# A change to a kernel

A Trainium2 kernel in raw Bass. Each change is traced through the code before it is run; then its result is given, and at the end why.

## The inputs

From the reference program:

~~~python
kernel_name = 'mk_gps_d1_gnn_r8_3ffd64'
~~~

The reference program's inputs, by name, type and shape:

~~~text
x: float32 [6250, 256]
src: int32 [106250]
dst: int32 [106250]
edge_weight: float32 [106250]
L0_gnn_weight: float32 [256, 256]
L0_mix_Wqkv: float32 [1536, 256]
L0_mix_Wout: float32 [256, 512]
L0_mix_bout: float32 [256]
L0_ffn_gate_w: float32 [256, 16]
L0_ffn_gate_b: float32 [16]
L0_ffn_w1: float32 [16, 256, 512]
L0_ffn_b1: float32 [16, 512]
L0_ffn_w2: float32 [16, 512, 256]
L0_ffn_b2: float32 [16, 256]
L0_ffn_gamma: float32 [256]
L0_ffn_beta: float32 [256]
~~~

## The kernel

This version passes the check below. Parts that the changes do not touch are left out, as marked.

~~~python
from contextlib import ExitStack
import concourse.bass as bass
from concourse import mybir
F32 = mybir.dt.float32
I32 = mybir.dt.int32
U32 = mybir.dt.uint32
ALU = mybir.AluOpType
ACT = mybir.ActivationFunctionType
AX = mybir.AxisListType
P = 128
N = 6250
D = 256
KD = D // P
CH = 7
NC = 7
NT = NC * CH
NP = NT * P
PADDED = NP - N
HEADS, DH = 8, 64
# ... lines 20 to 23 left out
GT = 3
WIN = 4
W = P // WIN
BT = GT * WIN
TILES = -(-EDGES // P)
NB = -(-TILES // BT)
NG = NB * WIN
ET = NB * BT
# ... lines 32 to 34 left out
E, F = 16, 512
FC = F // P
TS = 128
W1ROW = KD * F + FC
W2ROW = FC * D
W2BROW = W2ROW + D
PT = (0, 14, 26, 35, 42, NT)
NPART = len(PT) - 1
MOST = max(b - a for a, b in zip(PT, PT[1:]))
ROWS_OF = [min(N, PT[p + 1] * P) - PT[p] * P for p in range(NPART)]
NPOS = [(2 * n + E * (TS - 1)) // TS for n in ROWS_OF]
SURE = [-(-2 * n // TS) for n in ROWS_OF]
POS0 = [sum(NPOS[:p]) for p in range(NPART + 1)]
NPOSITIONS = POS0[NPART]
PART = [max(p for p in range(NPART) if PT[p] <= q) for q in range(NT)]
# ... lines 50 to 59 stand in the diff
def complete(q):
# ... lines 61 to 130 stand in the diff
MIXES = [w[1] for w in ORDER if w[0] == "mix"]
GATES = [w[1] for w in ORDER if w[0] == "gate"]
FINS = [w[1] for w in ORDER if w[0] == "fin1"]
MIX_AT = {q: n for n, q in enumerate(q for g in MIXES for q in range(*GROUPS[g]))}
GATE_AT = {q: n for n, q in enumerate(q for g in GATES for q in range(*GROUPS[g]))}
_AT = {w[:2]: n for n, w in enumerate(ORDER)}
GATES_BEFORE = [sum(b - a for o, (a, b) in enumerate(GROUPS) if _AT["gate", o] < _AT["mix", g]) for g in range(len(GROUPS))]
MIXES_BEFORE = [sum(b - a for o, (a, b) in enumerate(GROUPS) if _AT["mix", o] < _AT["gate", g]) for g in range(len(GROUPS))]
FIN_AT = {q: n for n, q in enumerate(q for f in FINS for q in range(*FIN[f]))}
assert MIXES == GATES == list(range(len(GROUPS)))
assert [w[1:] for w in ORDER if w[0] == "moe"] == [(p, j) for p in range(NPART) for j in range(NPOS[p])]
assert sorted(FIN_AT) == list(range(NT)) and FINS == [w[1] for w in ORDER if w[0] == "fin2"]
assert [w[1] for s in POOL_AFTER for w in s if w[0] == "pick"] == FINS
assert [w[1] for s in POOL_AFTER for w in s if w[0] == "scatter"] == list(range(NPART))
TURNS = [("kv", q) for q in range(NT)]
for _w in ORDER:
    if _w[0] in ("mix", "gate"):
        TURNS += [(_w[0], q) for q in range(*GROUPS[_w[1]])]
    if _w[0] == "rank":
# ... lines 150 to 161 stand in the diff
    return sum(g % XB == s for g in range(POS0[p + 1]))
def gps_layer(nc, x, src, dst, first_dst, edge_w, gnn_w, wkv, wq, wout, bout, gate_w, gate_b,
              w1b, w2b, gamma, beta, out):
    table = nc.dram_tensor("normed_rows", (NP, D), F32, kind="Internal").ap()
    xs = [nc.dram_tensor(f"rows_by_slot{i}", (XROWS[i], D), F32, kind="Internal").ap() for i in range(2)]
    ys = [nc.dram_tensor(f"results_by_slot{i}", (NPOS[i] * TS + (2 * P if i == NPART - 1 else 0), D), F32, kind="Internal").ap() for i in range(NPART)]
    with ExitStack() as ctx:
        def sb(name, shape, dt=F32):
            return ctx.enter_context(nc.sbuf_tensor(name, shape, dt))
        def sem(name):
            return ctx.enter_context(nc.semaphore(name))
        def sems(name, n):
            return [sem(f"{name}{i}") for i in range(n)]
        X2 = sb("X2", [P, NT, D])
        aggT = sb("aggT", [P, KD, NP])
        ring = sb("ring", [P, 2 * BT, D])
        S = [sb(f"S{i}", [P, BT, W]) for i in range(2)]
# ... lines 179 to 181 left out
        gnn_sb = sb("gnn_sb", [P, KD, D])
        M = sb("M", [P, KD, D])
        KV_ROOM = KD * 2 * INNER + 2 * NJ * D + NJ * P + 3 * 2 * INNER
        MOE_ROOM = WB * (W1ROW + W2BROW) + 2 * (FC * TS + KD * TS) + XB * D
        room = sb("room", [P, max(KV_ROOM, MOE_ROOM)])
        def carve(space):
            at = [0]
            def take(*shape):
                n = 1
                for k in shape:
                    n *= k
                at[0] += n
                assert at[0] <= space.shape[1]
                piece = space[:, at[0] - n:at[0]]
                return piece if len(shape) == 1 else piece.rearrange("p (a b) -> p a b", a=shape[0])
            return take
        take = carve(room[:, :])
        wkv_sb = take(KD, 2 * INNER)
        wq_sb = take(NJ, D)
        wout_sb = take(NJ, D)
        bd = take(NJ, P)
        sq = take(2 * INNER)
        T1 = sq.rearrange("p (a b) -> p a b", a=NJ)
        ks = [take(INNER) for _ in range(2)]
        vs = [take(INNER) for _ in range(2)]
        take = carve(room[:, :])
        w1_sb = [take(W1ROW) for _ in range(WB)]
        w2_sb = [take(W2BROW) for _ in range(WB)]
        hT = [take(FC, TS) for _ in range(2)]
# ... lines 211 to 227 stand in the diff
        upper = sb("upper", [P, P])
        gate_sb = sb("gate_sb", [P, KD, 96])
        bout_b = sb("bout_b", [P, D])
        gamma_b = sb("gamma_b", [P, D])
        beta_b = sb("beta_b", [P, D])
        gb_b = sb("gb_b", [P, E])
        logits = sb("logits", [P, MG, E])
        top8 = sb("top8", [P, MG, 8])
        top8_i = sb("top8_i", [P, MG, 8], U32)
        top = sb("top", [P, 2, NT])
        bn = sb("bn", [P, CH, 6])
        mv = sb("mv", [P, NT, 2])
        rstd = sb("rstd", [P, NT])
        nmr = sb("nmr", [P, NT])
        f_bn = sb("f_bn", [P, FG, 6])
        f_mv = sb("f_mv", [P, FG, 2])
        f_r = sb("f_r", [P, FG])
# ... lines 245 to 248 left out
        slot_f = sb("slot_f", [P, 2, NT])
        prob = sb("prob", [P, 2, NT])
        slot_i = sb("slot_i", [P, 2, NT], I32)
        etab = sb("etab", [1, NPOSITIONS], I32)
        taken = sb("taken", [1, NPOSITIONS], I32)
        fresh = sb("fresh", [1, NPOSITIONS], I32)
        small = sb("small", [P, 144])
# ... lines 256 to 265 stand in the diff
        base_b = flat[:, 2 * NG + NB:2 * NG + 2 * NB]
        ahead_w = flat[:, 2 * NG + 2 * NB:3 * NG + 2 * NB]
        gen_room = ring[:, GT:, :].rearrange("p a d -> p (a d)")
        iota_gen = gen_room[:, 0:GW]
# ... lines 270 to 274 left out
        rps = [ps[:, 2, i * E * MOST:(i + 1) * E * MOST] for i in range(2)]
# ... lines 276 to 280 left out
        xgps = ps[:, 6, 0:KD * TS]
# ... lines 282 to 287 left out
        x_in = sems("x_in", NC + 1)
# ... lines 289 to 298 left out
        gen_gathered = sems("gen_gathered", GT)
# ... lines 300 to 303 left out
        gathered = sems("gathered", 2)
# ... lines 305 to 320 left out
        k_scaled = sem("k_scaled")
        dots_done = sem("dots_done")
        bd_done = sem("bd_done")
        t1_done = sem("t1_done")
# ... lines 325 to 331 stand in the diff
        y_bn = sem("y_bn")
        y_stats = sem("y_stats")
        y_std = sem("y_std")
        y_recip = sem("y_recip")
        y_rstd = sem("y_rstd")
        y_normed = sem("y_normed")
        gated = sem("gated")
        logit_done = sem("logit_done")
        exp_in = sem("exp_in")
        exp_done = sem("exp_done")
# ... lines 342 to 348 stand in the diff
        w1_in = sems("w1_in", WB)
        w2_in = sems("w2_in", WB)
        l1_done = sem("l1_done")
        relu_done = sem("relu_done")
# ... lines 353 to 360 stand in the diff
        f_stats = sem("f_stats")
        f_std = sem("f_std")
# ... lines 363 to 369 stand in the diff
        def after_turn_used(eng, n):
            m = n - 2
            while m >= 0 and TURNS[m][0] == "rank":
                m -= 2
            if m >= 0:
                kind, q = TURNS[m]
                if kind == "kv":
                    eng.wait_ge(kv_done, q + 1)
                elif kind == "mix":
                    eng.wait_ge(mixed, MIX_AT[q] + 1)
                else:
                    eng.wait_ge(gated, GATE_AT[q] + 1)
        def where_taken(eng, p, j, work, done):
            g = POS0[p] + j
            if j < SURE[p]:
                work()
                return
            some = eng.value_load(taken[0:1, g:g + 1], min_val=0, max_val=1)
            with eng.If(some > 0):
                work()
# ... lines 390 to 392 left out
        def run(stages, slot):
            for stage in SLOTS[slot]:
                if stage[0] in stages:
                    stages[stage[0]](*stage[1:])
# ... lines 397 to 405 left out
        def _(sp):
            sp.dma_start(X2[:, 0:2, :], rows_of(x, 0, 2)).then_inc(x_in[0], 16)
            sp.dma_start(X2[:, 2:CH, :], rows_of(x, 2, CH - 2)).then_inc(x_in[NC], 16)
            for o, i in TABLES:
                sp.dma_start(o, i).then_inc(tables_in, 16)
            for c in range(1, NC):
                sp.dma_start(X2[:, c * CH:(c + 1) * CH, :], rows_of(x, c * CH, CH)).then_inc(x_in[c], 16)
            for o, i in CONSTS:
                sp.dma_start(o, i).then_inc(consts_in, 16)
            for c in range(NC):
                sp.wait_ge(normed, ACT_ROWS * (c + 1))
                sp.wait_ge(dve_normed, c + 1)
                sp.dma_start(rows_of(table, c * CH, CH), X2[:, c * CH:(c + 1) * CH, :]).then_inc(table_out, 16)
            for o, i in LATER:
                sp.dma_start(o, i).then_inc(later_in, 16)
            sp.wait_ge(table_out, 16 * NC)
            sp.wait_ge(flag_ready, 1)
            bad = sp.value_load(flag[0:1, 0:1], min_val=0, max_val=P)
            with sp.If(bad > 0):
                with sp.Fori(0, NG) as g:
                    sp.wait_ge(gen_done, g * NW + 1)
                    sp.dma_start(idx_gen[:, :], src[:, bass.ds(g * GT, GT)]).then_inc(gen_idx_in, 16)
            def load_rows(p, j):
                if j < NPOS[p]:
                    g = POS0[p] + j
                    after(sp, xg_turned, g - XB + 1)
                    sp.dma_start(xg[g % XB], xs[p % 2][j * TS:(j + 1) * TS, :]).then_inc(xg_in[g % XB], 16)
            def load_weights(p, j):
                if j >= NPOS[p]:
                    return
                g, s = POS0[p] + j, (POS0[p] + j) % WB
                def load():
                    e = sp.value_load(etab[0:1, g:g + 1], min_val=0, max_val=E - 1)
                    after(sp, relu_done, g - WB + 1)
                    sp.dma_start(w1_sb[s], w1b[bass.ds(e, 1)].rearrange("a p w -> (a p) w")).then_inc(w1_in[s], 16)
                    after(sp, y_done, g - WB + 1)
                    sp.dma_start(w2_sb[s], w2b[bass.ds(e, 1)].rearrange("a p w -> (a p) w")).then_inc(w2_in[s], 16)
# ... lines 443 to 445 left out
                new = sp.value_load(fresh[0:1, g:g + 1], min_val=0, max_val=1)
                with sp.If(new > 0):
                    load()
                with sp.Else():
                    sp.wait_ge(w1_in[s], 16 * (g // WB))
                    sp.sem_inc(w1_in[s], 16)
                    sp.wait_ge(w2_in[s], 16 * (g // WB))
                    sp.sem_inc(w2_in[s], 16)
            def moe(p, j):
# ... lines 455 to 462 stand in the diff
                    load_rows(p, 2)
                load_rows(p, j + 3)
                load_weights(p, j + 2)
            def store(f):
# ... lines 467 to 475 stand in the diff
            pool.memset(ones[:], 1.0).then_inc(pool_consts, 1)
            pool.memset(eps_t[:], EPS).then_inc(pool_consts, 1)
            pool.memset(aggT[:, :, :], 0.0).then_inc(pool_consts, 1)
            pool.memset(bd, 0.0).then_inc(pool_consts, 1)
            pool.memset(zeros, 0.0).then_inc(pool_consts, 1)
# ... lines 481 to 489 left out
            ends = [b for b in range(1, NB) if begun(b) != begun(b - 1)] + [NB]
# ... lines 491 to 496 left out
            with pool.If(bad > 0):
                with pool.Fori(0, NG) as g:
                    pool.wait_ge(gen_idx_in, 16 * (g + 1))
                    pool.sem_inc(pool_past)
                    for t in range(GT):
                        pool.indirect_dma_start(
                            out=ring[:, t, :], out_offset=None, in_=table,
                            in_offset=bass.IndirectOffsetOnAxis(ap=idx_gen[:, t:t + 1], axis=0),
                        ).then_inc(gen_gathered[t], 16)
                pool.wait_ge(gen_done, NG * NW + 1)
            def scatter(p):
                pool.wait_ge(slots_done, p + 1)
                pool.wait_ge(y_normed, GATE_AT[PT[p + 1] - 1] + 1)
                if p == 0:
                    pool.wait_ge(zero_out, 16 * 3)
# ... lines 512 to 529 stand in the diff
                        pool.indirect_dma_start(
                            out=pk[i][k][:, n, :], out_offset=None, in_=ys[p],
                            in_offset=bass.IndirectOffsetOnAxis(ap=slot_i[:, k, q:q + 1], axis=0),
                        ).then_inc(picked[i], 16)
            pool.wait_ge(consts_in, 16 * len(CONSTS))
            for b in range(NB):
                after(pool, batch_done, b - 1)
                for m in range(min(BT, TILES - b * BT)):
                    pool.indirect_dma_start(
                        out=ring[:, b % 2 * BT + m, :], out_offset=None, in_=table,
                        in_offset=bass.IndirectOffsetOnAxis(ap=src_sb[:, b * BT + m:b * BT + m + 1], axis=0),
                    ).then_inc(gathered[b % 2], 16)
                for stage in POOL_AFTER[b]:
                    {"scatter": scatter, "pick": pick}[stage[0]](stage[1])
            for stage in POOL_AFTER[NB]:
                {"scatter": scatter, "pick": pick}[stage[0]](stage[1])
        @block.scalar
        def _(act):
            act.wait_ge(pool_consts, 2)
            for c in range(NC):
                act.wait_ge(stats_done, c + 1)
                act.activation(rstd[:, c * CH:(c + 1) * CH], mv[:, c * CH:(c + 1) * CH, 1], ACT.Sqrt,
                               bias=eps_t[:]).then_inc(std_done, 1)
                act.wait_ge(rstd_done, c + 1)
                for q in range(c * CH, c * CH + ACT_ROWS):
                    act.activation(X2[:, q, :], X2[:, q, :], ACT.Identity, bias=nmr[:, q:q + 1],
                                   scale=rstd[:, q:q + 1]).then_inc(normed, 1)
# ... lines 557 to 562 left out
            def zero_rows(t, rows):
                act.dma_start(t.rearrange("(p a) d -> p a d", p=P),
                              zeros.unsqueeze(1).to_broadcast([P, rows // P, D])).then_inc(zero_out, 16)
            def root(q):
                act.wait_ge(kv_var_done, q + 1)
                act.activation(kv_var[q % 2][:, :], kv_var[q % 2][:, :], ACT.Sqrt, bias=eps_t[:],
                               scale=1.0 / DH).then_inc(kv_std_done, 1)
            def kv(q):
                if q == 0:
                    copy_turned("kv", 0)
                if q + 1 < NT:
                    copy_turned("kv", q + 1)
# ... lines 575 to 577 left out
                after(act, kv_var_done, q)
                act.activation(sq, wide[q % 2], ACT.Square).then_inc(kv_squared, 1)
                after(act, dots_done, q - 1)
# ... lines 581 to 583 left out
                if q == 10:
                    zero_rows(ys[NPART - 1][DUMMY:, :], 2 * P)
            def mid(_):
                root(NT - 1)
                act.wait_ge(t1_done, 1)
                act.copy(T1, wide[0].rearrange("p (j d) -> p j d", j=NJ)).then_inc(t1_copied, 1)
# ... lines 590 to 607 stand in the diff
                    if q + 1 < b:
                        row(q + 1)
                    copy_turned("gate", q)
            def rank(p):
                nt = PT[p + 1] - PT[p]
                act.wait_ge(exp_in, p + 1)
                p1 = prob[:, 1, PT[p]:PT[p + 1]]
                act.activation(p1, p1, ACT.Exp).then_inc(exp_done, 1)
                act.wait_ge(turned, TURN_AT["rank", p] + 1)
                act.copy(before_me[:, 0:E * nt], rps[0][:, 0:E * nt])
                act.copy(tot[:, 0:E * nt], rps[1][:, 0:E * nt]).then_inc(turn_copied, 1)
            def xg_copy(g):
                act.wait_ge(xg_turned, g + 1)
                after(act, l1_done, g - 1)
                act.copy(xgT[g % 2], xgps.rearrange("p (k t) -> p k t", k=KD)).then_inc(xg_copied, 1)
# ... lines 623 to 626 left out
            def moe(p, j):
# ... lines 628 to 631 left out
                if j + 1 < NPOS[p]:
                    xg_copy(g + 1)
                def relu():
                    act.wait_ge(l1_done, g + 1)
                    after(act, l2_done, g - 1)
                    for f in range(FC):
                        r = act.activation(hT[s][:, f, :], hps[:, f * TS:(f + 1) * TS], ACT.Relu,
                                           bias=w1_sb[g % WB][:, KD * F + f:KD * F + f + 1])
                    r.then_inc(relu_done, 1)
                where_taken(act, p, j, relu, relu_done)
                if j:
# ... lines 643 to 654 stand in the diff
                act.activation(f_r[:, 0:n], f_mv[:, 0:n, 1], ACT.Sqrt, bias=eps_t[:]).then_inc(f_std, 1)
            for b in range(NB + 1):
                if b < NB:
# ... lines 658 to 665 stand in the diff
                for j in range(CH):
                    if j == 0:
                        dve.wait_ge(x_in[c], 16)
                    if c == 0 and j == 2:
                        dve.wait_ge(x_in[NC], 16)
                    dve.bn_stats(bn[:, j, :], X2[:, c * CH + j, :])
# ... lines 672 to 675 left out
            def scale_chunk(c):
                cols = slice(c * CH, (c + 1) * CH)
                dve.wait_ge(std_done, c + 1)
                dve.reciprocal(rstd[:, cols], rstd[:, cols])
                dve.drain()
                dve.scalar_tensor_tensor(out=nmr[:, cols], in0=mv[:, cols, 0], scalar=-1.0, in1=rstd[:, cols],
                                         op0=ALU.mult, op1=ALU.mult)
                dve.drain().then_inc(rstd_done, 1)
                for q in range(c * CH + ACT_ROWS, (c + 1) * CH):
                    ins = dve.tensor_scalar(X2[:, q, :], X2[:, q, :], rstd[:, q:q + 1], nmr[:, q:q + 1],
                                            ALU.mult, ALU.add)
# ... lines 687 to 760 left out
            def select(b):
                cols = slice(b * BT, (b + 1) * BT)
                after(dve, batch_done, b - 1)
                dve.tensor_tensor(S[b % 2][:, :, :], iota[:, 0:W].unsqueeze(1).to_broadcast([P, BT, W]),
                                  dstrel[:, cols].unsqueeze(2).to_broadcast([P, BT, W]), ALU.is_equal).then_inc(compared, 1)
# ... lines 766 to 768 left out
                dve.tensor_tensor(S[b % 2][:, :, :], S[b % 2][:, :, :],
                                  ew[:, cols].unsqueeze(2).to_broadcast([P, BT, W]), ALU.mult).then_inc(selected, 1)
            def add(b):
                start = dve.value_load(base_i[0:1, b:b + 1], min_val=0, max_val=NP - P)
                dve.wait_ge(placed_done, b + 1)
                after(dve, agg_added, b)
                win = aggT[:, :, bass.ds(start, P)]
                dve.tensor_tensor(win, win, placed[b % 2].rearrange("p (k n) -> p k n", k=KD), ALU.add).then_inc(agg_added, 1)
            def scale_k(q):
# ... lines 778 to 780 left out
                dve.tensor_tensor(kv_s[:, :], kv_r[:, 0:HEADS], kv_r[:, HEADS:], ALU.mult).then_inc(kv_s_done, 1)
                dve.wait_ge(kv_s_done, q + 1)
                after(dve, dots_done, q - 1)
                dve.tensor_tensor(ks[q % 2].rearrange("p (h d) -> p h d", d=DH),
                                  wide[q % 2][:, 0:INNER].rearrange("p (h d) -> p h d", d=DH),
                                  kv_s[:, :].unsqueeze(2).to_broadcast([P, HEADS, DH]), ALU.mult).then_inc(k_scaled, 1)
            def kv(q):
# ... lines 788 to 790 left out
                dve.tensor_reduce(kv_var[q % 2][:, :], sq.rearrange("p (h d) -> p h d", d=DH), AX.X,
                                  ALU.add).then_inc(kv_var_done, 1)
            def mid(_):
                scale_k(NT - 1)
                dve.wait_ge(dots_done, NT)
                for a in range(2):
                    half = slice(a * DH, (a + 1) * DH)
                    dve.tensor_scalar(bd[half, :, half], dotps[half, :, half], 1.0 / N, None, ALU.mult).then_inc(bd_done, 1)
                dve.wait_ge(later_in, 16 * len(LATER))
# ... lines 800 to 811 stand in the diff
                        biased(q + 1)
                    dve.wait_ge(mixed, MIX_AT[q] + 1)
                    dve.wait_ge(x_biased, MIX_AT[q] + 1)
                    dve.tensor_tensor(X2[:, q, :], X2[:, q, :], lps[MIX_AT[q] % 2], ALU.add).then_inc(x2_done, 1)
                    if q > a:
                        stats(q - 1)
                stats(b - 1)
                dve.wait_ge(y_bn, MIX_AT[b - 1] + 1)
# ... lines 820 to 825 stand in the diff
                dve.reciprocal(rstd[:, a:b], rstd[:, a:b]).then_inc(y_recip, 1)
                dve.wait_ge(y_recip, g + 1)
                dve.scalar_tensor_tensor(out=nmr[:, a:b], in0=mv[:, a:b, 0], scalar=-1.0, in1=rstd[:, a:b],
                                         op0=ALU.mult, op1=ALU.mult).then_inc(y_rstd, 1)
                for q in range(a, b):
                    dve.wait_ge(gated, GATE_AT[q] + 1)
                    dve.tensor_tensor(logits[:, q - a, :], gps[GATE_AT[q] % 2][:, 0:E], gb_b[:, :], ALU.add).then_inc(logit_done, 1)
                dve.drain()
                for i in range(b - a):
                    dve.max(out=top8[:, i, :], in_=logits[:, i, :])
                dve.drain()
                for i in range(b - a):
                    dve.max_index(out=top8_i[:, i, :], in_max=top8[:, i, :], in_values=logits[:, i, :])
                dve.drain()
                dve.tensor_copy(top[:, :, a:b], top8[:, 0:b - a, 0:2].rearrange("p j k -> p k j"))
                dve.tensor_copy(slot_f[:, :, a:b], top8_i[:, 0:b - a, 0:2].rearrange("p j k -> p k j"))
                dve.drain()
            def views(p):
                nt = PT[p + 1] - PT[p]
                return nt, slice(PT[p], PT[p + 1]), [t[:, 0:E * nt] for t in (H1, H2, Hs, before_me, scan, tot)]
            def rank(p):
                nt, cols, (h1, h2, hs, _, _, _) = views(p)
                dve.tensor_tensor(prob[:, 1, cols], top[:, 1, cols], top[:, 0, cols], ALU.subtract).then_inc(exp_in, 1)
                for k, h in enumerate((h1, h2)):
                    dve.tensor_tensor(h.rearrange("p (e i) -> p e i", e=E), iota[:, 0:E].unsqueeze(2).to_broadcast([P, E, nt]),
# ... lines 851 to 861 left out
                dve.tensor_tensor(hs, h1, h2, ALU.add).then_inc(hot_done, 1)
            def slots(p):
# ... lines 864 to 866 left out
                dve.wait_ge(turn_copied, TURN_AT["rank", p] + 1)
# ... lines 868 to 897 left out
                same = Hs[0:1, 64:64 + npos - WB]
# ... lines 899 to 914 left out
                if p == NPART - 1:
# ... lines 916 to 921 left out
                    for k in range(2):
                        dve.tensor_tensor(small[:, 134 + k:135 + k], small[:, 132 + k:133 + k], pad, ALU.mult)
                    dve.drain()
                    for k in range(2):
                        dve.tensor_tensor(slot_f[:, k, NT - 1:NT], slot_f[:, k, NT - 1:NT], small[:, 134 + k:135 + k], ALU.add)
# ... lines 927 to 929 left out
                dve.tensor_scalar(prob[:, 0, cols], prob[:, 1, cols], 1.0, None, ALU.add)
                dve.drain().then_inc(slots_done, 1)
                dve.reciprocal(prob[:, 0, cols], prob[:, 0, cols])
                dve.drain()
                dve.tensor_tensor(prob[:, 1, cols], prob[:, 1, cols], prob[:, 0, cols], ALU.mult)
            def moe_y(p, j):
# ... lines 936 to 938 left out
                after(dve, ys_out[s], 16 * (g // 2))
                dve.tensor_tensor(yo[s], ops, w2_sb[g % WB][:, W2ROW:], ALU.add).then_inc(y_done, 1)
            def moe(p, j):
                if j:
                    moe_y(p, j - 1)
                if j + 1 == NPOS[p]:
                    moe_y(p, j)
# ... lines 946 to 961 stand in the diff
                for n in range(b - a):
                    dve.wait_ge(f_bn_done, n0 + n + 1)
                    agg = dve.bn_aggr(f_mv[:, n, :], f_bn[:, n, :])
                agg.then_inc(f_stats, 1)
            def fin2(f):
                a, b = FIN[f]
# ... lines 968 to 984 stand in the diff
                if b + 1 < NB:
                    select(b + 1)
                if b:
                    add(b - 1)
                run({"kv": kv, "mid": mid, "mix": mix, "gate": gate, "rank": rank, "slots": slots, "moe": moe,
                     "fin1": fin1, "fin2": fin2}, b)
        @block.tensor
        def _(pe):
            def edges(b):
                pe.wait_ge(selected, b + 1)
                pe.wait_ge(gathered[b % 2], 16 * sum(min(BT, TILES - o * BT) for o in range(b % 2, b + 1, 2)))
                after(pe, agg_added, b - 1)
                for t in range(GT):
                    for w in range(WIN):
                        m = w * GT + t
                        mm = pe.matmul(acc[b % 2][w * W:(w + 1) * W, :], S[b % 2][:, m, :], ring[:, b % 2 * BT + m, :],
# ... lines 1001 to 1003 left out
            def place(b):
                pe.wait_ge(acc_copied, b + 1)
                pe.wait_ge(pm_ready, b + 1)
                for k in range(KD):
# ... lines 1008 to 1010 left out
            def turn(kind, q, rows):
                n = TURN_AT[kind, q]
                after(pe, turn_copied, n)
                for k in range(KD):
                    mm = pe.transpose(tps[:, k * P:(k + 1) * P], rows[:, k * P:(k + 1) * P], ident[:])
                mm.then_inc(turned, 1)
# ... lines 1017 to 1033 left out
            def kv(q):
# ... lines 1035 to 1041 left out
            def mid(_):
# ... lines 1043 to 1050 left out
                for k in range(KD):
# ... lines 1052 to 1056 left out
            def mix(g):
                a, b = GROUPS[g]
                turn("mix", a, X2[:, a, :])
                for q in range(a, b):
                    if q + 1 < b:
                        turn("mix", q + 1, X2[:, q + 1, :])
                    n, t = MIX_AT[q], TURN_AT["mix", q]
                    pe.wait_ge(turn_copied, t + 1)
                    pe.wait_ge(agg_added, complete(q))
                    after(pe, x2_done, n - 1)
                    after(pe, logit_done, GATES_BEFORE[g])
                    for k in range(KD):
                        pe.matmul(lps[n % 2], tT[t % 2][:, k * P:(k + 1) * P], M[:, k, :], start=(k == 0), stop=False)
                    for k in range(KD):
                        mm = pe.matmul(lps[n % 2], aggT[:, k, q * P:(q + 1) * P], gnn_sb[:, k, :], start=False, stop=(k == KD - 1))
                    mm.then_inc(mixed, 1)
            def gate(g):
# ... lines 1074 to 1080 stand in the diff
                        turn_y(q + 1)
                    n, t = GATE_AT[q], TURN_AT["gate", q]
                    pe.wait_ge(turn_copied, t + 1)
                    after(pe, logit_done, n - 1)
                    after(pe, x2_done, MIXES_BEFORE[g])
                    for k in range(KD):
                        mm = pe.matmul(gps[n % 2], tT[t % 2][:, k * P:(k + 1) * P], gate_sb[:, k, :],
                                       start=(k == 0), stop=(k == KD - 1))
                    mm.then_inc(gated, 1)
            def rank(p):
                nt = PT[p + 1] - PT[p]
                pe.wait_ge(hot_done, p + 1)
                after(pe, turn_copied, TURN_AT["rank", p])
                for k, by in enumerate((upper, ones)):
                    mm = pe.matmul(rps[k][:, 0:E * nt], by[:, :], Hs[:, 0:E * nt], start=True, stop=True, skip_group_check=True)
                mm.then_inc(turned, 1)
            def xg_turn(g):
                pe.wait_ge(xg_in[g % XB], 16 * (g // XB + 1))
                after(pe, xg_copied, g)
                for k in range(KD):
# ... lines 1101 to 1124 left out
            def moe(p, j):
# ... lines 1126 to 1207 left out
~~~

## The check

Each version is built for the chip and then run in the instruction-level simulator with its race detector on. The run must end, and the outputs must be finite and agree with the reference within bounds. A version can fail by a data race, a semaphore race, a deadlock, NaN or inf, wrong values, a read of memory that it has not written, or a refusal by the build. The simulator fills memory that was never written with NaN and refuses most reads of bytes that still belong to an earlier tile.

## Change 1, to the kernel above

~~~diff
--- before.py
+++ after.py
@@ -50,10 +50,12 @@
 XROWS = [max(NPOS[i::2]) * TS + 2 * P for i in range(2)]
 DUMMY = NPOS[-1] * TS
 WB = 3
+XA = 6
 XB = 4
-MG = 5
+MG = 2
 GROUPS = [(a + i, min(a + i + MG, b)) for a, b in zip(PT, PT[1:]) for i in range(0, b - a, MG)]
 FG = 4
+FB = 3
 FIN = [(a + i, min(a + i + FG, b)) for a, b in zip(PT, PT[1:]) for i in range(0, b - a, FG)]
 FIN_OF = [[f for f in range(len(FIN)) if PART[FIN[f][0]] == p] for p in range(NPART)]
 SLACK = 6
@@ -61,70 +63,84 @@
     return min(NB, -(-(EDGES * P * (q + 1) + N * P * SLACK) // (N * P * BT)))
 def begun(b):
     return sum(complete(q) <= b for q in range(NT))
-KV_SLOTS = 20
-ROOM = 12.8
-EXPERT = 4.5
+GATHER, EDGES_PE, KV_PE, MID_PE, MIX_PE, GATE_PE, TAKEN_PE, LEFT_PE = 1.254, 2.1, 5.0, 11.0, 2.1, 1.0, 3.75, 1.5
+LAG = 3.0
 def plan():
     slots = [[] for _ in range(NB + 1)]
     pool = [[] for _ in range(NB + 1)]
-    for q in range(NT):
-        slots[q * KV_SLOTS // NT].append(("kv", q))
-    slots[KV_SLOTS - 1].append(("mid", 0))
-    mixed, gated, ready = 0, 0, {}
-    tiles = []
-    def gate(work, g, b):
-        work.append(("gate", g))
-        if GROUPS[g][1] in PT:
-            p = PART[GROUPS[g][0]]
-            work += [("rank", p), ("slots", p)]
-            ready[p] = b + 4
-            pool[min(b + 2, NB)].append(("scatter", p))
-            tiles.extend((p, j) for j in range(NPOS[p]))
-    for b in range(KV_SLOTS, NB):
-        room = ROOM
-        work = slots[b]
-        while gated < mixed:
-            gate(work, gated, b)
-            room -= 0.66 * (GROUPS[gated][1] - GROUPS[gated][0])
-            gated += 1
-        while mixed < len(GROUPS) and complete(GROUPS[mixed][1] - 1) <= b and room > 0:
-            work.append(("mix", mixed))
-            room -= 1.95 * (GROUPS[mixed][1] - GROUPS[mixed][0])
-            mixed += 1
-        while tiles and ready[tiles[0][0]] <= b and room > 0:
-            p, j = tiles.pop(0)
-            work.append(("moe", p, j))
-            room -= EXPERT if j < SURE[p] + 8 else 1.5
+    kvs = list(range(NT))
+    mixes, gates, routes = list(range(len(GROUPS))), [], []
+    tiles, ready = [], {}
+    landed, now = 0.0, 0.0
+    todo, begun_fins = list(range(len(FIN))), []
+    def emit(work, b, part_ready):
+        if routes:
+            what, p = routes.pop(0)
+            work.append((what, p))
+            if what == "slots":
+                ready[p] = b + 4
+                pool[min(b + 3, NB)].append(("scatter", p))
+                tiles.extend((p, j) for j in range(NPOS[p]))
+            return 0.5
+        if len(gates) > 1 or gates and not (mixes and complete(GROUPS[mixes[0]][1] - 1) <= b):
+            g = gates.pop(0)
+            work.append(("gate", g))
+            if GROUPS[g][1] in PT:
+                p = PART[GROUPS[g][0]]
+                routes.extend([("rank", p), ("slots", p)])
+            return GATE_PE * (GROUPS[g][1] - GROUPS[g][0])
+        if mixes and complete(GROUPS[mixes[0]][1] - 1) <= b:
+            g = mixes.pop(0)
+            gates.append(g)
+            work.append(("mix", g))
+            return MIX_PE * (GROUPS[g][1] - GROUPS[g][0])
+        return 0.0
+    def expert(work, b):
+        if not tiles or ready[tiles[0][0]] > b:
+            return 0.0
+        p, j = tiles.pop(0)
+        work.append(("moe", p, j))
+        return TAKEN_PE if j < SURE[p] + 9 else LEFT_PE
+    for b in range(NB):
+        landed += GATHER * BT
+        now = max(now, landed) + EDGES_PE
+        until = landed + GATHER * (BT + sum(2 * (PT[w[1] + 1] - PT[w[1]]) for w in pool[b])) + LAG
+        while now < until:
+            before = now
+            if kvs:
+                slots[b].append(("kv", kvs.pop(0)))
+                now += KV_PE
+                if not kvs:
+                    slots[b + 1].append(("mid", 0))
+                continue
+            if ("mid", 0) in slots[b + 1]:
+                break
+            if slots[b] == [("mid", 0)]:
+                now += MID_PE
+            now += emit(slots[b], b, ready)
+            now += expert(slots[b], b)
+            if now == before:
+                break
+        landed += GATHER * sum(2 * (PT[w[1] + 1] - PT[w[1]]) for w in pool[b])
     tail = slots[NB]
-    def experts(n):
-        for _ in range(n):
-            if tiles and ready[tiles[0][0]] < NB:
-                tail.append(("moe",) + tiles.pop(0))
-    def fin(f):
-        tail.append(("fin1", f))
-        tail.append(("fin2", f))
-    while mixed < len(GROUPS) or gated < len(GROUPS):
-        while gated < mixed:
-            gate(tail, gated, NB)
-            gated += 1
-            experts(2)
-        if mixed < len(GROUPS):
-            tail.append(("mix", mixed))
-            mixed += 1
-            experts(2)
-    todo = list(range(len(FIN)))
+    while mixes or gates or routes:
+        emit(tail, NB - 1 if False else NB, ready)
+        if len(tiles) and ready[tiles[0][0]] < NB + 3:
+            expert(tail, NB + 3)
+    def next_fin():
+        if begun_fins:
+            tail.append(("fin2", begun_fins.pop()))
+        if todo and (PART[FIN[todo[0]][0]] < (tiles[0][0] if tiles else NPART)):
+            begun_fins.append(todo[0])
+            tail.append(("fin1", todo.pop(0)))
     while tiles:
+        next_fin()
         for _ in range(3):
-            if tiles:
-                tail.append(("moe",) + tiles.pop(0))
-        if todo and PART[FIN[todo[0]][0]] < (tiles[0][0] if tiles else NPART - 1):
-            fin(todo.pop(0))
-    for f in todo:
-        fin(f)
-    fins = [w[1] for w in tail if w[0] == "fin1"]
-    picks = [("pick", f) for f in fins]
-    at = [w[0] for w in pool[NB]].index("scatter") if pool[NB] else 0
-    pool[NB] = picks[:2] + pool[NB] + picks[2:]
+            expert(tail, NB + 4)
+    while todo or begun_fins:
+        next_fin()
+    picks = [("pick", w[1]) for w in tail if w[0] == "fin1"]
+    pool[NB] = [w for w in pool[NB] if w[1] < NPART - 1] + picks[:2] + [("scatter", NPART - 1)] + picks[2:]
     return slots, pool
 SLOTS, POOL_AFTER = plan()
 ORDER = [w for s in SLOTS for w in s]
@@ -150,12 +166,9 @@
         TURNS.append(("rank", _w[1]))
 TURN_AT = {t: n for n, t in enumerate(TURNS)}
 def fin_buffer(f):
-    return FINS.index(f) % 2
+    return FINS.index(f) % FB
 def fin_before(f):
-    same = [g for g in FINS[:FINS.index(f)] if fin_buffer(g) == fin_buffer(f)]
-    return sum(FIN[g][1] - FIN[g][0] for g in same), (same[-1] if same else None)
-def sent_before(p, i):
-    return sum(PT[o + 1] - PT[o] > i for o in range(p))
+    return sum(FIN[g][1] - FIN[g][0] for g in FINS[:FINS.index(f)] if fin_buffer(g) == fin_buffer(f))
 def positions_with(s, p):
     return sum(g % 2 == s for g in range(POS0[p + 1]))
 def rows_loaded(s, p):
@@ -211,17 +224,16 @@
         xg = [take(D) for _ in range(XB)]
         xgT = [take(KD, TS) for _ in range(2)]
         R = E * MOST
-        take = carve(aggT[:, 0, 0:PT[1] * P])
+        desk = sb("desk", [P, 6 * R + 2 * D + max(NPOS) * E])
+        take = carve(desk[:, :])
         H1, H2, Hs, before_me, scan, tot = [take(R) for _ in range(6)]
-        take = carve(aggT[:, 1, 0:PT[1] * P])
+        cmp_t = take(max(NPOS), E)
         yo = [take(D) for _ in range(2)]
-        cmp_t = take(max(NPOS), E)
         dstrel = sb("dstrel", [P, ET])
         ew = sb("ew", [P, ET])
         src_sb = sb("src_sb", [P, ET], I32)
         relp = sb("relp", [P, NB])
         base_i = sb("base_i", [P, NB], I32)
-        tile_in = sb("tile_in", [P, MOST, D])
         ident = sb("ident", [P, P])
         iota = sb("iota", [P, P])
         ones = sb("ones", [P, P])
@@ -256,10 +268,11 @@
         flag = sb("flag", [1, 1], I32)
         idx_gen = sb("idx_gen", [P, GT], I32)
         dst_gen = sb("dst_gen", [P, GT])
-        pk = [[ring[:, BT * i + k * FG:BT * i + (k + 1) * FG, :] for k in range(2)] for i in range(2)]
-        zt = [ring[:, BT * i + 2 * FG:BT * (i + 1), :] for i in range(2)]
-        zeros = tile_in[:, 0, :]
-        flat = tile_in[:, 1:, :].rearrange("p a d -> p (a d)")
+        last_add = [aggT[:, :, q * P:(q + 1) * P] for q in range(NT)]
+        pk = [[ring[:, (2 * i + k) * FG:(2 * i + k + 1) * FG, :] for k in range(2)] for i in range(FB)]
+        zt = [pk[i][0] for i in range(FB)]
+        zeros = desk[:, 0:D]
+        flat = desk[:, D:]
         first_i = flat[:, 0:NG].bitcast(I32)
         base_w = flat[:, NG:2 * NG]
         lowest = flat[:, 2 * NG:2 * NG + NB]
@@ -325,7 +338,7 @@
         t1_copied = sem("t1_copied")
         m_done = sem("m_done")
         m_copied = sem("m_copied")
-        x_again = sems("x_again", MG)
+        x_again = sems("x_again", XA)
         x_biased = sem("x_biased")
         mixed = sem("mixed")
         x2_done = sem("x2_done")
@@ -342,7 +355,8 @@
         hot_done = sem("hot_done")
         slots_done = sem("slots_done")
         zero_out = sem("zero_out")
-        scattered = sems("scattered", MOST)
+        scattered = sem("scattered")
+        w_done = sem("w_done")
         xg_in = sems("xg_in", XB)
         xg_turned = sem("xg_turned")
         xg_copied = sem("xg_copied")
@@ -353,8 +367,7 @@
         l2_done = sem("l2_done")
         y_done = sem("y_done")
         ys_out = sems("ys_out", 2)
-        picked = sems("picked", 2)
-        z_row = sem("z_row")
+        picked = sems("picked", FB)
         f_half = sem("f_half")
         f_summed = sem("f_summed")
         f_bn_done = sem("f_bn_done")
@@ -363,7 +376,7 @@
         f_recip = sem("f_recip")
         f_scaled = sem("f_scaled")
         f_done = sem("f_done")
-        f_out = sems("f_out", 2)
+        f_out = sems("f_out", FB)
         def after(eng, s, n):
             if n > 0:
                 eng.wait_ge(s, n)
@@ -455,8 +468,7 @@
                 if j == 0:
                     sp.wait_ge(slots_done, p + 1)
                     load_weights(p, 0)
-                    for i in range(PT[p + 1] - PT[p]):
-                        sp.wait_ge(scattered[i], 32 * (sent_before(p, i) + 1))
+                    sp.wait_ge(scattered, 32 * PT[p + 1])
                     load_rows(p, 0)
                     load_rows(p, 1)
                     load_weights(p, 1)
@@ -467,9 +479,15 @@
                 for i, q in enumerate(range(*FIN[f])):
                     sp.wait_ge(f_done, FIN_AT[q] + 1)
                     sp.dma_start(out[q * P:(q + 1) * P, :], zt[fin_buffer(f)][:, i, :]).then_inc(f_out[fin_buffer(f)], 16)
+            late = []
+            def fin2(f):
+                for o in late:
+                    store(o)
+                late[:] = [f]
             for b in range(NB + 1):
-                run({"moe": moe, "fin2": store}, b)
-            for i in range(2):
+                run({"moe": moe, "fin2": fin2}, b)
+            store(late[0])
+            for i in range(FB):
                 sp.wait_ge(f_out[i], 16 * sum(FIN[f][1] - FIN[f][0] for f in FINS if fin_buffer(f) == i))
         @block.gpsimd
         def _(pool):
@@ -512,18 +530,16 @@
                 if p >= 2:
                     for s in range(XB):
                         pool.wait_ge(xg_in[s], 16 * rows_loaded(s, p - 2))
-                for i, q in enumerate(range(PT[p], PT[p + 1])):
+                for q in range(PT[p], PT[p + 1]):
                     for k in range(2):
                         pool.indirect_dma_start(
                             out=xs[p % 2], out_offset=bass.IndirectOffsetOnAxis(ap=slot_i[:, k, q:q + 1], axis=0),
-                            in_=tile_in[:, i, :], in_offset=None).then_inc(scattered[i], 16)
+                            in_=X2[:, q, :], in_offset=None).then_inc(scattered, 16)
             def pick(f):
                 p, i = PART[FIN[f][0]], fin_buffer(f)
                 for s in range(2):
                     pool.wait_ge(ys_out[s], 16 * positions_with(s, p))
-                prior = fin_before(f)[1]
-                if prior is not None:
-                    pool.wait_ge(f_summed, FIN_AT[FIN[prior][1] - 1] + 1)
+                after(pool, f_out[i], 16 * fin_before(f))
                 pool.wait_ge(batch_done, NB)
                 for n, q in enumerate(range(*FIN[f])):
                     for k in range(2):
@@ -590,18 +606,17 @@
                 act.wait_ge(m_done, 1)
                 act.copy(M[:, :, :], wide[1][:, 0:KD * D].rearrange("p (k d) -> p k d", k=KD)).then_inc(m_copied, 1)
             def mix(g):
-                for i, q in enumerate(range(*GROUPS[g])):
+                for q in range(*GROUPS[g]):
                     copy_turned("mix", q)
-                    act.dma_start(X2[:, q, :], x[q * P:(q + 1) * P, :]).then_inc(x_again[i], 16)
+                    act.dma_start(X2[:, q, :], x[q * P:(q + 1) * P, :]).then_inc(x_again[q % XA], 16)
             def gate(g):
                 a, b = GROUPS[g]
                 act.wait_ge(y_stats, g + 1)
                 act.activation(rstd[:, a:b], mv[:, a:b, 1], ACT.Sqrt, bias=eps_t[:]).then_inc(y_std, 1)
                 act.wait_ge(y_rstd, g + 1)
                 def row(q):
-                    i = q - PT[PART[q]]
-                    after(act, scattered[i], 32 * sent_before(PART[q], i))
-                    act.activation(tile_in[:, i, :], X2[:, q, :], ACT.Identity, bias=nmr[:, q:q + 1],
+                    act.wait_ge(w_done, GATE_AT[q] + 1)
+                    act.activation(X2[:, q, :], X2[:, q, :], ACT.Identity, bias=nmr[:, q:q + 1],
                                    scale=rstd[:, q:q + 1]).then_inc(y_normed, 1)
                 row(a)
                 for q in range(a, b):
@@ -643,12 +658,6 @@
                     store_y(p, j - 1)
                 if j + 1 == NPOS[p]:
                     store_y(p, j)
-            def fin1(f):
-                i = fin_buffer(f)
-                after(act, f_out[i], 16 * fin_before(f)[0])
-                for n, q in enumerate(range(*FIN[f])):
-                    act.activation(zt[i][:, n, :], X2[:, q, :], ACT.Identity, bias=nmr[:, q:q + 1],
-                                   scale=rstd[:, q:q + 1]).then_inc(z_row, 1)
             def fin2(f):
                 n = FIN[f][1] - FIN[f][0]
                 act.wait_ge(f_stats, FINS.index(f) + 1)
@@ -658,8 +667,7 @@
                     act.wait_ge(batch_done, b + 1)
                     after(act, placed_done, b - 1)
                     act.copy(accs[b % 2][:, :], acc[b % 2]).then_inc(acc_copied, 1)
-                run({"kv": kv, "mid": mid, "mix": mix, "gate": gate, "rank": rank, "moe": moe, "fin1": fin1,
-                     "fin2": fin2}, b)
+                run({"kv": kv, "mid": mid, "mix": mix, "gate": gate, "rank": rank, "moe": moe, "fin2": fin2}, b)
         @block.vector
         def _(dve):
             def stats_chunk(c):
@@ -800,12 +808,14 @@
             def mix(g):
                 a, b = GROUPS[g]
                 def biased(q):
-                    i = q - a
-                    dve.wait_ge(x_again[i], 16 * sum(GROUPS[o][1] - GROUPS[o][0] > i for o in range(g + 1)))
+                    dve.wait_ge(x_again[q % XA], 16 * (q // XA + 1))
                     dve.tensor_tensor(X2[:, q, :], X2[:, q, :], bout_b[:, :], ALU.add).then_inc(x_biased, 1)
                 def stats(q):
                     dve.wait_ge(x2_done, MIX_AT[q] + 1)
                     dve.bn_stats(bn[:, q - a, :], X2[:, q, :]).then_inc(y_bn, 1)
+                def last(q):
+                    dve.tensor_tensor(last_add[q], X2[:, q, :].rearrange("p (k n) -> p k n", k=KD),
+                                      beta_b[:, :].rearrange("p (k n) -> p k n", k=KD), ALU.add).then_inc(w_done, 1)
                 biased(a)
                 for q in range(a, b):
                     if q + 1 < b:
@@ -820,6 +830,8 @@
                 for q in range(a, b):
                     agg = dve.bn_aggr(mv[:, q, :], bn[:, q - a, :])
                 agg.then_inc(y_stats, 1)
+                for q in range(a, b):
+                    last(q)
             def gate(g):
                 a, b = GROUPS[g]
                 dve.wait_ge(y_std, g + 1)
@@ -946,16 +958,16 @@
             def fin1(f):
                 a, b = FIN[f]
                 i, n0 = fin_buffer(f), FIN_AT[a]
-                dve.wait_ge(picked[i], 32 * (fin_before(f)[0] + b - a))
-                for k in range(2):
-                    for n in range(b - a):
-                        q, z = a + n, zt[i][:, n, :]
-                        if k == 0:
-                            dve.wait_ge(z_row, n0 + n + 1)
-                        else:
-                            dve.wait_ge(f_half, n0 + n + 1)
-                        dve.scalar_tensor_tensor(out=z, in0=pk[i][k][:, n, :], scalar=prob[:, k, q:q + 1], in1=z,
-                                                 op0=ALU.mult, op1=ALU.add).then_inc((f_half, f_summed)[k], 1)
+                dve.wait_ge(picked[i], 32 * (fin_before(f) + b - a))
+                for n in range(b - a):
+                    q, z = a + n, zt[i][:, n, :]
+                    dve.scalar_tensor_tensor(out=z, in0=z, scalar=prob[:, 0, q:q + 1], in1=X2[:, q, :],
+                                             op0=ALU.mult, op1=ALU.add).then_inc(f_half, 1)
+                for n in range(b - a):
+                    q, z = a + n, zt[i][:, n, :]
+                    dve.wait_ge(f_half, n0 + n + 1)
+                    dve.scalar_tensor_tensor(out=z, in0=pk[i][1][:, n, :], scalar=prob[:, 1, q:q + 1], in1=z,
+                                             op0=ALU.mult, op1=ALU.add).then_inc(f_summed, 1)
                 for n in range(b - a):
                     dve.wait_ge(f_summed, n0 + n + 1)
                     dve.bn_stats(f_bn[:, n, :], zt[i][:, n, :]).then_inc(f_bn_done, 1)
@@ -968,17 +980,17 @@
                 i, n0 = fin_buffer(f), FIN_AT[a]
                 dve.wait_ge(f_stats, FINS.index(f) + 1)
                 for n in range(b - a):
-                    q, z = a + n, zt[i][:, n, :]
+                    z = zt[i][:, n, :]
                     dve.scalar_tensor_tensor(out=z, in0=z, scalar=f_mv[:, n, 0:1], in1=gamma_b[:, :],
-                                             op0=ALU.subtract, op1=ALU.mult)
-                    dve.tensor_tensor(X2[:, q, :], X2[:, q, :], beta_b[:, :], ALU.add).then_inc(f_scaled, 1)
+                                             op0=ALU.subtract, op1=ALU.mult).then_inc(f_scaled, 1)
                 dve.wait_ge(f_std, FINS.index(f) + 1)
                 dve.reciprocal(f_r[:, 0:b - a], f_r[:, 0:b - a]).then_inc(f_recip, 1)
                 dve.wait_ge(f_recip, FINS.index(f) + 1)
                 for n in range(b - a):
-                    q, z = a + n, zt[i][:, n, :]
+                    q = a + n
+                    z = zt[i][:, n, :].rearrange("p (k n) -> p k n", k=KD)
                     dve.wait_ge(f_scaled, n0 + n + 1)
-                    dve.scalar_tensor_tensor(out=z, in0=z, scalar=f_r[:, n:n + 1], in1=X2[:, q, :],
+                    dve.scalar_tensor_tensor(out=z, in0=z, scalar=f_r[:, n:n + 1], in1=last_add[q],
                                              op0=ALU.mult, op1=ALU.add).then_inc(f_done, 1)
             select(0)
             for b in range(NB + 1):
@@ -1074,7 +1086,7 @@
                 a, b = GROUPS[g]
                 def turn_y(q):
                     pe.wait_ge(y_normed, GATE_AT[q] + 1)
-                    turn("gate", q, tile_in[:, q - PT[PART[q]], :])
+                    turn("gate", q, X2[:, q, :])
                 turn_y(a)
                 for q in range(a, b):
                     if q + 1 < b:
~~~

### Trace

1. Hunks in order.
- Constants: XA=6, MG 5→2, FB=3.
- `plan()` rewritten: one mix, gate or route at a time, one expert after each, `fin1` and `fin2` split, scatter in pool slot b+3.
- `fin_buffer` becomes modulo 3; `fin_before` returns a count; `sent_before` is gone.
- New SBUF `desk` holds H1..tot, `cmp_t`, `yo`, and early on `zeros` and `flat`; `tile_in` is gone.
- `last_add[q]` is a view of aggT; `pk` and `zt` are re-cut from ring.
- Semaphores: `x_again` 6, one `scattered`, new `w_done`, `picked` and `f_out` 3; `z_row` gone.
- SP waits on one `scattered` count and stores one fin late. Pool scatters from X2, and a pick waits `f_out`.
- ACT normalises X2 in place; its `fin1` goes. DVE gains `last(q)`; `fin1`, `fin2` and PE's gate turn change operands.

2. Space and bounds. PT[1]=14, so R=16*14=224 and 6R=1344. NPOS[0]=(3584+1920+112)//128: E*(TS-1)=2032, 5616//128=43, so `cmp_t` is 688 and `yo` 512. `desk` is 2544 words, 10176 B, against 14336 B freed by `tile_in`. `flat` has 2288 words; its last printed slice ends at 3*NG+2*NB=14*NB. EDGES is left out; an assumed 16 edges per node (NB=66) gives 924, inside. Ring: (2*2+1+1)*4=24 rows, exactly 2*BT.

3. In-place X2. Can ACT overwrite raw rows that DVE still needs? `last(q)` reads X2 and increments `w_done`; `row(q)` waits `w_done, GATE_AT[q] + 1`. MIXES and GATES are both asserted in order, so the indices match. `bn_stats` precedes `y_stats`, which ACT waits. That overwrite is ordered. Later readers of X2 (PE turn, scatter, `fin1`) want the normalised row and nothing writes it again; `fin2` no longer adds beta into X2.

4. `last_add[q]` in aggT. PE reads aggT columns of q in the mix matmul, and DVE has waited `mixed, MIX_AT[q] + 1`. PE itself waited `agg_added, complete(q)`. In slot b DVE has done `add(b - 1)`, so agg_added reaches b ≥ complete(q). Could a later `add` hit those columns? Edges are ordered by destination and complete(q) carries six tiles of slack; a window reaching lower would add placed zeros to those columns. The base computation is left out. All later adds and the write are on DVE; if they shared columns, a wait or an explicit drain would have to stand between. `beta_b` is among the LATER loads, and `mid` waits `later_in`.

5. Values. Before: zt = normed + prob0*y0 + prob1*y1, then LN, gamma, plus raw X2 + beta. Now z = y0*prob0 + X2 (normalised), then y1, then LN, plus last_add. Both sides are split `(k n)` with k=2, n=128, so columns 0..127 pair with k=0. The shapes are [P,2,128] on DVE in SBUF, which is legal. The sum is the same.

6. `x_again[q % XA]`. Can the increment of q+6 meet q's wait 16*(q//6+1)? ACT issues q+6 after `copy_turned("mix", q+6)`, which needs PE's turn of q+6. PE issues that after matmuls of at least q+4, which waited x2_done for q+3; DVE did that after q's wait. For q=0 the next is q=6: x2_done is 4 by then. The wait is unambiguous.

7. `desk` against zeros. H1 is desk[0:224], which `zeros` still feeds to three DMAs. Does anything order DVE's `rank(0)` after them? In the version that passes, ACT's gate(0) wrote tile_in[:,0], the same zeros buffer, so some order to that point holds there. `rank(0)` follows gate(0)'s `gated`, hence ACT's row(0). The new writer is later than the old one; the wait itself is not traced here and remains a small risk. `flat` likewise.

8. Single `scattered`. SP waits `32 * PT[p + 1]`: 448, 832, 1120, 1344, 1568. Increments of scatter(p+1) could fill the count of p unless scatter(p+1) is issued after SP's wait, or after the increments that this wait counts. The old ACT wait on scattered is gone, but the order can come from the plan: scatter(p+1) waits `slots_done, p + 2`, and it is enough that DVE's slots(p+1) follows some `moe_y(p, 0)`, which depends on `xg_in` and so on SP's wait.

9. Plan by hand, assuming NB=66, complete(q)=ceil((16(q+1)+6)/12). Slot 0: landed 15.05, now 17.15, until 33.1, so 4 kv; slot 1 takes 2, slot 2 takes 3. Average 2.6, kv ends about slot 17 or 18, mid next. The 14 waiting tiles cost 43, so slots(0) falls near 22, scatter in 25, ready 26. Part 0 experts cost 37*3.75+6*1.5=148; about 10.6 per slot is free, so slots 26 to 40. complete(25)=36: slots(1) near 37, after moe(0,1). Part 1 (133) runs 41 to about 52; slots(2) near 48. Part 2 (110) runs about 53 to 61; slots(3) near 58. Part 3 starts about 62; complete(48)=66, so slots(4) is in the tail, after moe(3,1). The order of step 8 holds for each p, with about four slots to spare at the end.

10. Deadlock over `xg_in`: scatter(2) near 51 needs part 0 rows loaded (by 40); scatter(3) near 60 needs part 1 (about 52); scatter(4) in the tail needs part 2 (about 61). Each is met by earlier slots. An expert of p comes at b+4 and its scatter after gather b+3, so PE does not wait on a later gather. These estimates rest on the assumed EDGES.

11. Tail. Pool issues pick 0, pick 1, scatter 4, pick 2 and on. Picks 0 and 1 want part 0's `ys_out` and `batch_done, NB`. pick 3 waits f_out[0] for fin 0, stored by SP at fin2(1). DVE's fin1(3) follows fin2(2), so the store is already reachable; no cycle. Last: `store(late[0])` sends the final fin, then the three f_out totals match.

12. Fin buffers. z is `pk[i][0]` in place; `f_half` guards the second pass, `f_summed` the stats. Reuse of pk waits all prior stores of that buffer, which wait `f_done`, after both pk reads. `f_mv`, `f_bn` and `f_r` are single, but `fin1(f+1)` comes after `fin2(f)` on DVE, which waited `f_std`; ACT's next f_r write waits the next `f_stats`.

13. MG=2. logits, top8 and top8_i are indexed q-a ≤ 1. Odd parts (9, 7, 7) end in groups of one. Mix may run two groups ahead of gate; `GATES_BEFORE` and `MIXES_BEFORE` are computed from ORDER. An expert may fall between rank and slots; H1..tot are disjoint from `yo` in `desk`. The PSUM banks of the expert stage are partly left out.

14. Weighing. No certain fault was found. The riskiest change is the shared `scattered` count, closed by the plan placing moe(p,1) before slots(p+1) on DVE; the riskiest new access is `last_add[q]`, closed by `dve.wait_ge(mixed, MIX_AT[q] + 1)`. What remains is a semaphore race or a race on desk's zeros. The forecast is a pass.

Verdict before the run: it passes the check (chance of passing: 74 in 100).

### Result

The version passed the check. It also gave the right result on a Trainium2 chip.

## Why change 1 passed

A near version failed with a semaphore race:

~~~text
SemaphoreRace: Activation (I-10839) increments semaphore 155:x_again0 from 16 to 32 and is not ordered after DVE (I-15743)'s wait for it >= 16, which can be met by Activation (I-10831) (incremented it to 16) and also by this update: on hardware the wait may pass after either.
~~~

From that version to this one:

~~~diff
--- before.py
+++ after.py
@@ -51,4 +51,5 @@
 DUMMY = NPOS[-1] * TS
 WB = 3
+XA = 6
 XB = 4
 MG = 2
@@ -338,5 +339,5 @@
         m_done = sem("m_done")
         m_copied = sem("m_copied")
-        x_again = sems("x_again", MG)
+        x_again = sems("x_again", XA)
         x_biased = sem("x_biased")
         mixed = sem("mixed")
@@ -606,7 +607,7 @@
                 act.copy(M[:, :, :], wide[1][:, 0:KD * D].rearrange("p (k d) -> p k d", k=KD)).then_inc(m_copied, 1)
             def mix(g):
-                for i, q in enumerate(range(*GROUPS[g])):
+                for q in range(*GROUPS[g]):
                     copy_turned("mix", q)
-                    act.dma_start(X2[:, q, :], x[q * P:(q + 1) * P, :]).then_inc(x_again[i], 16)
+                    act.dma_start(X2[:, q, :], x[q * P:(q + 1) * P, :]).then_inc(x_again[q % XA], 16)
             def gate(g):
                 a, b = GROUPS[g]
@@ -808,6 +809,5 @@
                 a, b = GROUPS[g]
                 def biased(q):
-                    i = q - a
-                    dve.wait_ge(x_again[i], 16 * sum(GROUPS[o][1] - GROUPS[o][0] > i for o in range(g + 1)))
+                    dve.wait_ge(x_again[q % XA], 16 * (q // XA + 1))
                     dve.tensor_tensor(X2[:, q, :], X2[:, q, :], bout_b[:, :], ALU.add).then_inc(x_biased, 1)
                 def stats(q):
~~~

The easiest place to break is the reuse of an `x_again` semaphore. ACT issues the reload of `q` after `copy_turned("mix", q)`, so PE's progress up to its turn of `q` is what holds it back, and no printed wait there is on DVE's add. PE turns a new group's first tile before that tile's matmul, and the only wait of matmul `n` on DVE's adds into X2 is `after(pe, x2_done, n - 1)`.

In the near version `i` restarts in each group, so with MG = 2 tiles 0 and 2 share `x_again[0]`. Before turn 2 PE has passed matmul 1, whose `x2_done` count is 0, so it does not wait for those adds. Nothing makes DVE pass its wait for 16 before ACT raises 16 to 32. The message states exactly this for `x_again0`; its first two increments, to 16 and to 32, are those of tiles 0 and 2, and no printed wait orders the second after the first.

Here `x_again[q % XA]` reuses semaphore 0 at tile 6. Turn 6 follows matmul 5, which waited `x2_done` ≥ 4. DVE made those four increments after passing tile 0's wait. `16 * (q // XA + 1)` gives the matching target. A turn of q + 6 always follows matmul q + 4 at least, which waited for q + 3, past tile q's own add.

The rule comes from the message: an increment that could also satisfy a wait must be ordered after it, or after the increments that the wait counted. With MG = 5 the starting kernel had reuse five tiles apart in full groups.

The trace in hindsight. Step 6 decided it: it recounted the reuse distance and found `x2_done` at 4 before tile 6, which is right. Steps 2, 9 and 10 rested on an assumed EDGES, step 4 on the left-out window bases, and step 7 on a wait for `zeros` that it did not trace. The pass settles those for the check with this plan; the reported chip run adds only a right result. The final step ranked the shared `scattered` count as riskiest, while the near run broke on `x_again`, which step 6 had already closed.

To carry over. When a change shrinks groups whose index picks a semaphore, recount the reuse distance against how far the incrementing engine may run ahead, and find the wait that places the next increment after the earlier wait, or after the increments that the earlier wait counted.
